# A change to a kernel

A Trainium2 kernel in raw Bass. Each change is traced through the code before it is run; then its result is given, and at the end why.

## The inputs

From the reference program:

~~~python
kernel_name = 'mk_recurrent_d4_jaxref_r8_f28c00'
~~~

The reference program's inputs, by name, type and shape:

~~~text
L0_attn_x: float32 [16, 512, 128]
L0_attn_Wq: float32 [128, 128]
L0_attn_Wk: float32 [128, 128]
L0_attn_Wv: float32 [128, 128]
L0_attn_Wo: float32 [128, 128]
L0_ffn_expert_embeddings: float32 [8, 128]
L0_ffn_first_linear: float32 [8, 256, 128]
L0_ffn_second_linear: float32 [8, 128, 256]
L1_attn_Mq: float32 [128, 512]
L1_attn_Mk: float32 [128, 512]
L1_attn_Mv: float32 [128, 128]
L1_ffn_wqkv: float32 [2, 128, 1536]
L1_ffn_q_scale: float32 [2, 64]
L1_ffn_k_scale: float32 [2, 64]
L1_ffn_wo: float32 [2, 512, 128]
L1_ffn_ln_g: float32 [2, 128]
L1_ffn_ln_b: float32 [2, 128]
L1_ffn_w1: float32 [2, 128, 682]
L1_ffn_b1: float32 [2, 682]
L1_ffn_w2: float32 [2, 341, 128]
L1_ffn_b2: float32 [2, 128]
L2_attn_Wqkv: float32 [384, 128]
L2_attn_bqkv: float32 [384]
L2_attn_Wpre: float32 [16, 16]
L2_attn_Wpost: float32 [16, 16]
L2_attn_Wout: float32 [128, 128]
L2_attn_bout: float32 [128]
L2_ffn_Wg: float32 [8, 128]
L2_ffn_bg: float32 [8]
L2_ffn_W1: float32 [8, 64, 128]
L2_ffn_W2: float32 [8, 128, 64]
L3_attn_W: float32 [128, 384]
L3_ffn_wg_red: float32 [16, 128]
L3_ffn_wg: float32 [8, 16]
L3_ffn_w1: float32 [8, 128, 512]
L3_ffn_b1: float32 [8, 512]
L3_ffn_w2: float32 [8, 512, 128]
L3_ffn_b2: float32 [8, 128]
~~~

## The kernel

This version passes the check below. Parts that the changes do not touch are left out, as marked.

~~~python
import math
from contextlib import ExitStack
import numpy as np
import concourse.bass as bass
from concourse import mybir
F32 = mybir.dt.float32
BF16 = mybir.dt.bfloat16
ALU = mybir.AluOpType
ACT = mybir.ActivationFunctionType
AX = mybir.AxisListType
P = 128
D = 128
T = 512
NC = T // P
# ... lines 15 to 19 left out
class Chain:
    def __init__(self, eng, sem):
        self.eng, self.sem, self.n = eng, sem, 0
    def restart(self):
        self.eng.sem_clear(self.sem)
        self.n = 0
    def __call__(self, ins):
        self.n += 1
        ins.then_inc(self.sem, 1)
        self.eng.wait_ge(self.sem, self.n)
class Rows:
    def __init__(self, nc, ctx, tag, x_dram):
        def sb(name, shape, dt=F32):
            return ctx.enter_context(nc.sbuf_tensor(f"{tag}_{name}", shape, dt))
        def sem(name):
            return nc.alloc_semaphore(f"{tag}_{name}")
        self.nc = nc
        self.x_dram = x_dram.rearrange("b (c p) d -> b p c d", p=P)
# ... lines 38 to 43 left out
        self.xn = sb("xn", [P, NC, D])
        self.xT = sb("xT", [D, T])
# ... lines 46 to 50 left out
        self.xn_ready = sem("xn_ready")
        self.xn_turned = sem("xn_turned")
        self.xT_ready = sem("xT_ready")
    def load(self, sp, b, at):
        sp.wait_ge(self.x_free, b + 1)
        sp.dma_start(self.x[:], self.x_dram[at]).then_inc(self.x_loaded, 16)
    def before_loop(self, dve):
        dve.memset(self.half[:], -0.5).then_inc(self.half_ready, 1)
        dve.memset(self.stats[:], 0.0).then_inc(self.x_free, 1)
    def root(self, pool, b):
        pool.wait_ge(self.half_ready, 1)
        pool.wait_ge(self.var_ready, b + 1)
        pool.tensor_tensor(self.rstd[:], self.var_eps[:], self.half[:], ALU.pow).then_inc(self.rstd_ready, 1)
    def moments_of(self, dve, chain, b):
        dve.wait_ge(self.x_loaded, b * 16 + 16)
        for c in range(NC):
            last = dve.bn_stats(self.stats[:, c, :], self.x[:, c, :])
        chain(last)
        for c in range(NC):
            last = dve.bn_aggr(self.moments[:, c, :], self.stats[:, c, :])
        chain(last)
        dve.tensor_scalar(self.var_eps[:], self.moments[:, :, 1], EPS, None, ALU.add).then_inc(self.var_ready, 1)
    def normalise(self, dve, b):
        dve.wait_ge(self.rstd_ready, b + 1)
        for c in range(NC):
            last = dve.tensor_scalar(self.xn[:, c, :], self.x[:, c, :], self.moments[:, c, 0:1],
                                     self.rstd[:, c:c + 1], ALU.subtract, ALU.mult)
            last.then_inc(self.xn_ready, 1)
        dve.wait_ge(self.xn_ready, b * NC + NC)
        dve.sem_inc(self.x_free, 1)
    def turn(self, pe, bank, ident, b):
        pe.wait_ge(self.xn_ready, b * NC + NC)
        for c in range(NC):
            last = pe.transpose(bank[:, c * P:(c + 1) * P], self.xn[:, c, :], ident[:])
        last.then_inc(self.xn_turned, 1)
# ... lines 86 to 88 left out
def attention_phase(nc, dram, tag, kind, x_dram, s_dram, batches):
    H = 1 if kind == "triu" else 16
    DH = D // H
    U = NC * H
    causal, mixed, triu = kind == "causal", kind == "mixed", kind == "triu"
    with nc.cleanup_on_exit(), ExitStack() as ctx:
        def sb(name, shape, dt=F32):
            return ctx.enter_context(nc.sbuf_tensor(f"{tag}_{name}", shape, dt))
        def sem(name):
            return nc.alloc_semaphore(f"{tag}_{name}")
        def ps(name):
            return ctx.enter_context(nc.psum_tensor(f"{tag}_{name}_ps", [P, 512], F32))
        rows = Rows(nc, ctx, tag, x_dram)
        ident = sb("ident", [P, P])
        n_w = {"causal": 3, "mixed": 5, "triu": 3}[kind]
        w_in = sb("w_in", [D, n_w, D])
        qT, kT = sb("qT", [D, T]), sb("kT", [D, T])
        v = sb("v", [P, NC, H, 32] if causal else [P, NC, D])
        NS = 3 if causal else 2
        probs = sb("probs", [P, NS, T])
        RT = 8 if causal else 2
        probsT = sb("probsT", [P, RT, T])
        neg_max = sb("neg_max", [P, NS])
        row_sum = sb("row_sum", [P, U])
        inv_sum = sb("inv_sum", [P, U])
        o = sb("o", [P, NC, D])
        s_out = sb("s_out", [P, NC, D])
        if not triu:
            w_out = sb("w_out", [D, D])
            oT = sb("oT", [D, T])
# ... lines 119 to 124 left out
        if mixed:
            b_in = sb("b_in", [D, 4])
            b_v = sb("b_v", [P, D])
            b_out = sb("b_out", [P, D])
            cos, sin = sb("cos", [D, T]), sb("sin", [D, T])
            cos_part, sin_part = sb("cos_part", [D, T]), sb("sin_part", [D, T])
            post = sb("post", [P, H, D])
            v_post = sb("v_post", [P, H, NC, D])
# ... lines 133 to 136 left out
        scores_ps = [ps(f"scores{n}") for n in range(NS)]
# ... lines 138 to 142 left out
        weights = sem("weights")
        pads = sem("pads")
        mask_ready = sem("mask_ready")
        projected = sem("projected")
        q_ready, k_ready, v_ready = sem("q_ready"), sem("k_ready"), sem("v_ready")
        v_post_ready = sem("v_post_ready")
        q_head_ready = sem("q_head_ready")
        scores_ready = sem("scores_ready")
        max_ready = sem("max_ready")
        probs_ready = sem("probs_ready")
        probs_turned = sem("probs_turned")
# ... lines 154 to 158 left out
        oT_ready = sem("oT_ready")
        y_ready = sem("y_ready")
        s_ready = sem("s_ready")
        s_stored = sem("s_stored")
        s_free = sem("s_free")
        dve_chain = sem("dve_chain")
        loads = [(ident[:], dram["ident"])]
# ... lines 166 to 177 left out
        SCORE_SCALE = 1.0 / math.sqrt(DH)
        MOMENTS, NORMALISE, TURN = (1, 2, 2) if triu else (U - 24, U - 20, U - 16)
        TURN_BEFORE = (TURN - 8) // H
        NG = U // 4
        s_rows = s_dram.rearrange("b (c p) d -> b p c d", p=P)
        used = (lambda c: (c + 1) * P) if causal else (lambda c: T)
        block = ctx.enter_context(nc.Block())
        @block.sync
        def _(sp):
            for dst, src in loads:
                sp.dma_start(dst, src).then_inc(weights, 16)
            rows.load(sp, 0, 0)
            with sp.Fori(0, batches) as b:
                rows.load(sp, b + 1, (b + 1) % batches)
                sp.wait_ge(s_ready, b + 1)
                sp.dma_start(s_rows[b], s_out[:]).then_inc(s_stored, 16)
                sp.wait_ge(s_stored, b * 16 + 16)
                sp.sem_inc(s_free, 1)
        @block.gpsimd
        def _(pool):
# ... lines 198 to 221 left out
        def _(act):
            def keep_projections(b):
                act.wait_ge(projected, b * 3 + 1)
                act.activation(qT[:], q_ps[:], ACT.Copy,
                               scale=(SCORE_SCALE if triu else 1.0)).then_inc(q_ready, 1)
# ... lines 227 to 239 left out
            with act.Fori(0, batches) as b:
                def exps(u):
                    c, h = divmod(u, H)
                    act.wait_ge(max_ready, b * U + (u + 1))
                    if u >= NS:
                        act.wait_ge(probs_turned, b * U + (u - NS + 1))
                    src = masked[:, u % 2, :] if triu else scores_ps[u % NS][:, 0:used(c)]
                    act.activation(probs[:, u % NS, 0:used(c)], src, ACT.Exp, bias=neg_max[:, u % NS:u % NS + 1],
                                   scale=1.0, accum_out=row_sum[:, u:u + 1]).then_inc(probs_ready, 1)
# ... lines 249 to 271 left out
        def _(dve):
# ... lines 273 to 298 left out
            with dve.Fori(0, batches) as b:
                chain.restart()
                def row_max(u):
# ... lines 302 to 312 left out
                    dve.tensor_reduce(neg_max[:, u % NS:u % NS + 1], src, AX.X, ALU.max,
                                      negate=True).then_inc(max_ready, 1)
# ... lines 315 to 326 left out
                def take_chunk(c):
# ... lines 328 to 330 left out
                    dve.tensor_tensor(o[:, c, :].rearrange("p (h d) -> p h d", h=H),
                                      b_ps[:].rearrange("p (h d) -> p h d", h=H)[:, :, 0:DH],
                                      inv_sum[:, heads].unsqueeze(2).to_broadcast([P, H, DH]),
                                      ALU.mult).then_inc(o_taken, 1)
                def take_unit(u):
# ... lines 336 to 338 left out
                    dst = s_out if triu else o
                    if h == 0:
                        if triu and c == 0:
                            dve.wait_ge(s_free, b + 1)
                        dve.tensor_scalar(dst[:, c, :], out_ps[u % 2][:, 0:D], inv_sum[:, u:u + 1], None,
                                          ALU.mult).then_inc(o_taken, 1)
                    else:
                        dve.wait_ge(o_taken, b * U + u)
                        dve.scalar_tensor_tensor(o[:, c, :], out_ps[u % 2][:, 0:D], inv_sum[:, u:u + 1],
                                                 o[:, c, :], ALU.mult, ALU.add).then_inc(o_taken, 1)
# ... lines 349 to 363 left out
                if mixed:
                    rotate_projections(b + 1)
                    dve.wait_ge(y_ready, b + 1)
                    dve.wait_ge(s_free, b + 1)
                    dve.tensor_tensor(s_out[:], turned_ps[1][:].rearrange("p (c d) -> p c d", c=NC),
                                      b_out[:].unsqueeze(1).to_broadcast([P, NC, D]),
                                      ALU.add).then_inc(s_ready, 1)
                if triu:
                    dve.wait_ge(o_taken, b * U + U)
                    dve.sem_inc(s_ready, 1)
        @block.tensor
        def _(pe):
            pe.wait_ge(weights, 16 * len(loads))
# ... lines 377 to 379 left out
            def project(b):
                pe.wait_ge(rows.xT_ready, b + 1)
                banks = [(0, b_ps), (3, scores_ps[0]), (1, a_ps), (4, scores_ps[1])] if mixed else \
                    [(0, q_ps), (1, k_ps)]
                for n, bank in banks:
                    pe.matmul(bank[:], w_in[:, n, :], rows.xT[:], start=True, stop=True).then_inc(projected, 1)
                for c in range(NC):
                    last = pe.matmul(out_ps[0][:, c * D:(c + 1) * D], rows.xT[:, c * P:(c + 1) * P], w_in[:, 2, :],
                                     start=True, stop=True)
                last.then_inc(projected, 1)
            rows.turn(pe, a_ps, ident, 0)
            project(0)
            with pe.Fori(0, batches) as b:
                pe.wait_ge(k_ready, b + 1)
                if triu:
                    pe.wait_ge(q_ready, b + 1)
                    pe.wait_ge(v_ready, b + 1)
                def scores(u):
# ... lines 398 to 400 left out
                    if u >= NS:
                        pe.wait_ge(probs_ready, b * U + (u - NS + 1))
# ... lines 403 to 406 left out
                    pe.matmul(scores_ps[u % NS][:, 0:used(c)], q, kT[:, 0:used(c)], start=not causal, stop=True,
                              skip_group_check=causal).then_inc(scores_ready, 1)
                def turn_probs(u):
                    c = u // H
                    pe.wait_ge(probs_ready, b * U + (u + 1))
                    if u >= 2:
                        pe.wait_ge(probsT_ready, b * U + (u - 1))
                    for j in range(used(c) // P):
                        last = pe.transpose(turned_ps[u % 2][:, j * P:(j + 1) * P],
                                            probs[:, u % NS, j * P:(j + 1) * P], ident[:])
                    last.then_inc(probs_turned, 1)
                def products(u):
                    c, h = divmod(u, H)
                    pe.wait_ge(probsT_ready, b * U + (u + 1))
                    if u == 0 and mixed:
                        pe.wait_ge(v_ready, b + 1)
                    if u >= 2:
                        pe.wait_ge(o_taken, b * U + (u - 1))
                    if mixed and c == 0:
                        pe.wait_ge(v_post_ready, b * H + (h + 1))
                    dst = out_ps[u % 2][:, 0:D]
# ... lines 428 to 433 left out
                def group_products(n, j):
                    c, four = divmod(n, H // 4)
                    if j == 0:
                        pe.wait_ge(probsT_ready, b * U + (4 * n + 4))
                        if n == 0:
                            pe.wait_ge(v_ready, b + 1)
                        if four == 0 and c >= 2:
                            pe.wait_ge(outT_kept, b * NC + (c - 1))
                    for k in range(4):
                        last = pe.matmul(out_ps[c % 2][32 * k:32 * k + 32, four * P:(four + 1) * P],
                                         v[:, j, 4 * four + k, :],
                                         probsT[:, (4 * n + k) % RT, j * P:(j + 1) * P], start=(j == 0),
# ... lines 446 to 448 left out
                def turn_out(c):
# ... lines 450 to 452 left out
                    if c == TURN_BEFORE:
                        pe.wait_ge(rows.xT_ready, b + 2)
                    for k in range(NC):
                        last = pe.transpose(b_ps[:, k * P:(k + 1) * P], outT[:, k, :], ident[:])
                    last.then_inc(out_turned, 1)
                for i in range(U + (8 if causal else 2)):
                    if i < U:
                        scores(i)
                    if causal:
                        if 2 <= i <= U + 1:
                            turn_probs(i - 2)
                        n, j = divmod(i - 6, 4)
                        if 0 <= n < NG and j <= n // (H // 4):
                            group_products(n, j)
                        if i == U + 5:
                            pe.wait_ge(probs_ready, b * U + U)
                            pe.wait_ge(outT_kept, b * NC + (NC - 1))
                            project(b + 1)
                        if i >= 23 and i % H == 7:
                            turn_out((i - 23) // H)
                    else:
                        if 1 <= i <= U:
                            turn_probs(i - 1)
                        if i >= 2:
                            products(i - 2)
                    if i == TURN:
                        if causal:
                            pe.wait_ge(o_taken, b * NC + TURN_BEFORE)
                        rows.turn(pe, a_ps, ident, b + 1)
                if not causal:
                    pe.wait_ge(o_taken, b * n_taken + (n_taken - 1))
                    project(b + 1)
                pe.wait_ge(o_taken, b * n_taken + n_taken)
                if not triu:
                    for c in range(NC):
                        last = pe.transpose(turned_ps[0][:, c * P:(c + 1) * P], o[:, c, :], ident[:])
                    last.then_inc(o_turned, 1)
                    pe.wait_ge(oT_ready, b + 1)
                    for c in range(NC):
                        last = pe.matmul(turned_ps[1][:, c * D:(c + 1) * D], oT[:, c * P:(c + 1) * P], w_out[:],
# ... lines 493 to 498 stand in the diff
            return ctx.enter_context(nc.sbuf_tensor(f"{tag}_{name}", [P, NC, D], F32))
        def sem(name):
            return nc.alloc_semaphore(f"{tag}_{name}")
        self.x_rows, self.s_rows, self.out_rows = (
            a.rearrange("b (c p) d -> b p c d", p=P) for a in (x_dram, s_dram, out_dram))
        self.x, self.s, self.y, self.e, self.out = sb("gx"), sb("gs"), sb("y"), sb("ge"), sb("gout")
        self.loaded = sem("gate_loaded")
        self.free = sem("gate_free")
        self.neg_abs_ready = sem("neg_abs_ready")
        self.exp_ready = sem("exp_ready")
        self.out_full = sem("out_full")
        self.stored = sem("stored")
        self.out_free = sem("out_free")
    def load(self, sp, b):
        sp.wait_ge(self.free, b + 1)
        sp.dma_start(self.x[:], self.x_rows[b]).then_inc(self.loaded, 16)
        sp.dma_start(self.s[:], self.s_rows[b]).then_inc(self.loaded, 16)
    def exp(self, act, b):
        act.wait_ge(self.neg_abs_ready, b + 1)
        act.activation(self.e[:], self.e[:], ACT.Exp).then_inc(self.exp_ready, 1)
    def finish(self, dve, chain, b):
        self.finish_first(dve, b)
        self.finish_rest(dve, chain, b)
    def finish_first(self, dve, b):
        dve.scalar_tensor_tensor(self.e[:], self.y[:], -1.0, self.y[:], ALU.mult,
                                 ALU.min).then_inc(self.neg_abs_ready, 1)
    def finish_rest(self, dve, chain, b):
        dve.wait_ge(self.loaded, b * 32 + 32)
        chain(dve.tensor_tensor(self.s[:], self.s[:], self.y[:], ALU.mult))
        dve.wait_ge(self.exp_ready, b + 1)
        chain(dve.scalar_tensor_tensor(self.y[:], self.y[:], 0.0, self.e[:], ALU.is_ge, ALU.max))
        dve.tensor_scalar(self.e[:], self.e[:], 1.0, None, ALU.add)
        chain(dve.tensor_tensor(self.s[:], self.s[:], self.y[:], ALU.mult))
        chain(dve.reciprocal(self.e[:], self.e[:]))
        chain(dve.tensor_tensor(self.s[:], self.s[:], self.e[:], ALU.mult))
        dve.wait_ge(self.out_free, b + 1)
        dve.tensor_tensor(self.out[:], self.s[:], self.x[:], ALU.add).then_inc(self.out_full, 1)
        dve.wait_ge(self.out_full, b + 1)
        dve.sem_inc(self.free, 1)
    def before_loop(self, pool):
        pool.sem_inc(self.free, 1)
        pool.sem_inc(self.out_free, 1)
    def store(self, sp, b):
        sp.wait_ge(self.out_full, b + 1)
        sp.dma_start(self.out_rows[b], self.out[:]).then_inc(self.stored, 16)
        sp.wait_ge(self.stored, b * 16 + 16)
        sp.sem_inc(self.out_free, 1)
def experts_phase(nc, dram, tag, kind, x_dram, s_dram, out_dram, batches):
    E = 8
    capacity, lora, top1 = kind == "capacity", kind == "lora", kind == "top1"
    I = {"capacity": 256, "lora": 64, "top1": 512}[kind]
    PAIR = max(1, P // I)
    K = max(1, I // P)
    G = E // PAIR
    CAPACITY = NB * T // E
    GR = 16
    with nc.cleanup_on_exit(), ExitStack() as ctx:
        def sb(name, shape, dt=F32):
            return ctx.enter_context(nc.sbuf_tensor(f"{tag}_{name}", shape, dt))
        def sem(name):
            return nc.alloc_semaphore(f"{tag}_{name}")
        def ps(name):
            return ctx.enter_context(nc.psum_tensor(f"{tag}_{name}_ps", [P, 512], F32))
        rows = Rows(nc, ctx, tag, x_dram)
        gate = Gate(nc, ctx, tag, x_dram, s_dram, out_dram)
        ident = sb("ident", [P, P])
# ... lines 565 to 571 left out
        first = sb("first", [P, NC, E])
# ... lines 573 to 600 left out
        weights = sem("weights")
# ... lines 602 to 612 left out
        dve_chain = sem("dve_chain")
        pre = {"capacity": "L0", "lora": "L2f", "top1": "L3f"}[kind]
        loads = [(ident[:], dram["ident"]), (rank[:], dram["rank"]), (w_gate[:], dram[f"{pre}_w_gate"]),
# ... lines 616 to 621 left out
        TURN = 2
        block = ctx.enter_context(nc.Block())
        @block.sync
        def _(sp):
            for dst, src in loads:
                sp.dma_start(dst, src).then_inc(weights, 16)
            rows.load(sp, 0, 0)
            with sp.Fori(0, batches) as b:
                gate.load(sp, b)
                rows.load(sp, b + 1, (b + 1) % batches)
                gate.store(sp, b)
        @block.gpsimd
        def _(pool):
            gate.before_loop(pool)
            if top1:
                pool.wait_ge(gate_weights, 2)
                pool.tensor_tensor(wg_norm[:], wg_norm[:], wg_half[:], ALU.pow).then_inc(gate_weights, 1)
            rows.root(pool, 0)
            with pool.Fori(0, batches) as b:
                rows.root(pool, b + 1)
        @block.scalar
        def _(act):
            act.wait_ge(weights, 16 * len(loads))
            if top1:
                act.wait_ge(gate_weights, 5)
                act.activation(wg_unitT[:], a_ps[0:GR, 0:E], ACT.Copy).then_inc(gate_weights, 1)
            def keep_next(r):
                act.wait_ge(rows.xn_turned, r + 1)
                act.activation(xT_next[:], a_ps[:], ACT.Copy).then_inc(next_ready, 1)
            def keep_reduced(r):
                act.wait_ge(reduced_done, r + 1)
                act.activation(reducedT[:], gatesT_ps[0:GR, :], ACT.Copy).then_inc(reduced_ready, 1)
            def exp_diff(r):
                act.wait_ge(diff_ready, r + 1)
                act.activation(diff[:], diff[:], ACT.Exp).then_inc(weight_ready, 1)
# ... lines 657 to 661 left out
            with act.Fori(0, batches) as b:
                for g in range(G):
                    if g >= 2:
                        act.wait_ge(y_done, b * E + (g - 1) * PAIR)
                    for k in range(K):
                        n = g * K + k
                        act.wait_ge(hidden_done, b * G * K + (n + 1))
                        bias = b1[:, n:n + 1] if top1 else 0.0
                        act.activation(hidden[:, g % 2, k, :], hidden_ps[n % 2][:], act_fn,
                                       bias=bias).then_inc(hidden_ready, 1)
# ... lines 672 to 679 left out
        def _(dve):
# ... lines 681 to 785 left out
        def _(pe):
# ... lines 787 to 859 left out
def grouped_attention_phase(nc, dram, tag, x_dram, s_dram, batches):
    G, S, W = 8, 8, 64
    R2 = S // 2
    U = R2 * G
# ... lines 864 to 866 left out
        def sb(name, shape, dt=F32):
            return ctx.enter_context(nc.sbuf_tensor(f"{tag}_{name}", shape, dt))
        def sem(name):
            return nc.alloc_semaphore(f"{tag}_{name}")
        def ps(name):
            return ctx.enter_context(nc.psum_tensor(f"{tag}_{name}_ps", [P, 512], F32))
        rows = Rows(nc, ctx, tag, x_dram)
        ident = sb("ident", [P, P])
        wq, wk, wv = sb("wq", [D, S * W]), sb("wk", [D, S, 2, W]), sb("wv", [D, D])
        qT = sb("qT", [P, G, S, T // G])
        kT = sb("kT", [P, G, S, T // G])
        xT_twice = sb("xT_twice", [D, G, 2, T // G])
        v = sb("v", [P, R2, G, 32])
        probs = sb("probs", [P, 2, G, S, T // G])
        neg_max = sb("neg_max", [P, 3])
        col_sum = sb("col_sum", [P, U])
        inv_sum = sb("inv_sum", [P, U])
        outT = sb("outT", [P, 2, T])
        s_out = sb("s_out", [P, NC, D])
        scores_ps = [ps("scores0"), ps("scores1"), ps("scores2")]
# ... lines 887 to 889 left out
        weights = sem("weights")
        pads = sem("pads")
        projected = sem("projected")
        q_kept, k_kept = sem("q_kept"), sem("k_kept")
        twice_ready = sem("twice_ready")
        v_projected, v_ready = sem("v_projected"), sem("v_ready")
        scores_ready, max_ready, probs_ready = sem("scores_ready"), sem("max_ready"), sem("probs_ready")
# ... lines 897 to 899 left out
        s_free, s_stored = sem("s_free"), sem("s_stored")
        dve_chain = sem("dve_chain")
        loads = [(ident[:], dram["ident"]), (wq[:], dram["L1_Mq"]), (wv[:], dram["L1_Mv"])]
        loads += [(wk[:, :, twice, :], dram["L1_Mk"].rearrange("d (s w) -> d s w", s=S)) for twice in range(2)]
        MOMENTS, NORMALISE, TURN = 8, 12, 14
        s_rows = s_dram.rearrange("b (c p) d -> b p c d", p=P)
# ... lines 906 to 908 left out
        block = ctx.enter_context(nc.Block())
        @block.sync
        def _(sp):
            for dst, src in loads:
                sp.dma_start(dst, src).then_inc(weights, 16)
            rows.load(sp, 0, 0)
            with sp.Fori(0, batches) as b:
                rows.load(sp, b + 1, (b + 1) % batches)
                sp.wait_ge(o_taken, b * 2 + 4)
                sp.dma_start(s_rows[b], s_out[:]).then_inc(s_stored, 16)
                sp.wait_ge(s_stored, b * 16 + 16)
                sp.sem_inc(s_free, 1)
        @block.gpsimd
        def _(pool):
            pool.sem_inc(s_free, 1)
            rows.root(pool, 0)
            with pool.Fori(0, batches) as b:
                rows.root(pool, b + 1)
# ... lines 927 to 978 left out
                def keep_v():
                    dve.wait_ge(v_projected, b + 1)
                    for half in range(2):
                        for n in range(2):
                            lo = half * 64
                            src = v_ps[n][lo:lo + 64, :].rearrange("p (g r two d) -> p r g two d", g=4, r=R2, two=2)
                            dve.tensor_copy(v[lo:lo + 64, :, n * 4:n * 4 + 4, 0:DV],
                                            src[:, :, :, half, :]).then_inc(v_ready, 1)
# ... lines 987 to 1044 left out
                def scores(u):
                    r, g = divmod(u, G)
                    if u >= 3:
                        pe.wait_ge(probs_ready, b * U + (u - 2))
                    pe.matmul(scores_ps[u % 3][:], kT[:, g, 2 * r:2 * r + 2, :].rearrange("p a t -> p (a t)"),
                              qT[:, g, :, :].rearrange("p s t -> p (s t)"), start=True,
                              stop=True).then_inc(scores_ready, 1)
                def project_v():
                    pe.wait_ge(o_taken, b * 2 + 2)
                    for g in range(G):
                        last = pe.matmul(v_ps[g // 4][:, (g % 4) * D:(g % 4 + 1) * D],
                                         xT_twice[:, g, :, :].rearrange("p a t -> p (a t)"), wv[:],
                                         start=True, stop=True)
                    last.then_inc(v_projected, 1)
# ... lines 1059 to 1090 left out
def local_transformer_phase(nc, dram, tag, x_dram, s_dram, out_dram, batches):
    L, H, W = 2, 8, 64
    HP = H // 2
    HID = 341
# ... lines 1095 to 1097 left out
    KEYS = P + W
    with nc.cleanup_on_exit(), ExitStack() as ctx:
        def sb(name, shape, dt=F32):
            return ctx.enter_context(nc.sbuf_tensor(f"{tag}_{name}", shape, dt))
        def sem(name):
            return nc.alloc_semaphore(f"{tag}_{name}")
        def ps(name):
            return ctx.enter_context(nc.psum_tensor(f"{tag}_{name}_ps", [P, 512], F32))
        rows = Rows(nc, ctx, tag, x_dram)
        gate = Gate(nc, ctx, tag, x_dram, s_dram, out_dram)
        x = gate.y
        ident, ident16 = sb("ident", [P, P]), sb("ident16", [P, P], BF16)
        band16, band = sb("band16", [P, KEYS], BF16), sb("band", [P, KEYS])
        rotary = sb("rotary", [P, 4, NC, W])
        scale = sb("scale", [P, 2, L, W])
# ... lines 1113 to 1125 left out
        cos_part, sin_part = sb("cos_part", [P, 2, T]), sb("sin_part", [P, 2, T])
        turned_rows = sb("turned_rows", [P, 2, T])
        qT, kT = sb("qT", [P, 2, HP, T]), sb("kT", [P, HP, T])
        v = sb("v", [P, NC, H * W])
        probs = sb("probs", [P, 3, 2, 2 * P])
        probsT = sb("probsT", [P, 2, 4 * P])
        row_max, neg_max = sb("row_max", [P, 3, 2]), sb("neg_max", [P, 3, 2])
        row_sum, inv_sum = sb("row_sum", [P, NC * H]), sb("inv_sum", [P, NC * H])
        neg_one = sb("neg_one", [P, 2])
        oT = sb("oT", [P, 2, 4, P])
# ... lines 1136 to 1139 left out
        mixed = sb("mixed", [P, 3, T])
# ... lines 1141 to 1145 left out
        weights = sem("weights")
# ... lines 1147 to 1154 left out
        scores_ready, max_ready, probs_ready = sem("scores_ready"), sem("max_ready"), sem("probs_ready")
        probs_scaled = sem("probs_scaled")
        probs_turned, probsT_ready, out_ready = sem("probs_turned"), sem("probsT_ready"), sem("out_ready")
        oT_ready = sem("oT_ready")
# ... lines 1159 to 1164 left out
        dve_chain, pool_chain = sem("dve_chain"), sem("pool_chain")
        loads = [(ident[:], dram["ident"]), (band[:], dram["band"]),
                 (rotary[:], dram["L1_rotary"]), (scale[:, 0], dram["L1_q_scale"].partition_broadcast(P)),
                 (scale[:, 1], dram["L1_k_scale"].partition_broadcast(P)),
                 (b2[:], dram["L1_b2"].partition_broadcast(P))]
# ... lines 1170 to 1180 left out
        block = ctx.enter_context(nc.Block())
        @block.sync
        def _(sp):
            for dst, src in loads:
                sp.dma_start(dst, src).then_inc(weights, 16)
            rows.load(sp, 0, 0)
            with sp.Fori(0, batches) as b:
                gate.load(sp, b)
                rows.load(sp, b + 1, (b + 1) % batches)
                gate.store(sp, b)
# ... lines 1191 to 1300 left out
                    def keep_oT(c):
                        act.wait_ge(out_ready, b * L * N_PAIR + (l * N_PAIR + (c + 1) * HP))
                        if c >= 2:
                            act.wait_ge(wo_done, b * L * NC + (l * NC + c - 1))
                        act.activation(oT[:, c % 2].rearrange("p k t -> p (k t)"), o_ps[c % 2][:],
                                       ACT.Copy).then_inc(oT_ready, 1)
# ... lines 1307 to 1326 left out
        def _(dve):
# ... lines 1328 to 1452 left out
        def _(pe):
            pe.wait_ge(weights, 16 * len(loads))
            pe.wait_ge(tables, 2)
            def turn(src):
                for c in range(NC):
                    last = pe.transpose(a_ps[:, c * P:(c + 1) * P], src[:, c, :], ident[:])
                return last
# ... lines 1460 to 1464 left out
            def project(b, l, j):
# ... lines 1466 to 1492 left out
            def up(b, l, k):
                m, ring = HK[k], up_banks[l]
                for j in (2 * k, 2 * k + 1):
# ... lines 1496 to 1498 left out
                    first = (j % 2) * HID + k * P
# ... lines 1500 to 1513 left out
            with pe.Fori(0, batches) as b:
                for l in range(L):
                    if l:
                        pe.wait_ge(x_ready, b * (2 * L - 1) + 2 * l)
                        turn(x).then_inc(x_turned, 1)
# ... lines 1519 to 1523 left out
                    def scores(i):
                        c, hp = divmod(i, HP)
                        lo = 0 if c else W
                        if i >= 3:
                            pe.wait_ge(probs_ready, b * L * N_PAIR + (l * N_PAIR + i - 2))
                        for hh in range(2):
                            dst = score_banks[i % 3][:, hh * KEYS + lo:(hh + 1) * KEYS]
# ... lines 1531 to 1533 left out
                        last.then_inc(scores_ready, 1)
                    def turn_probs(i):
                        c = i // HP
                        pe.wait_ge(probs_scaled, b * L * N_PAIR + (l * N_PAIR + i + 1))
# ... lines 1538 to 1545 left out
                        last.then_inc(probs_turned, 1)
                    def products(i):
                        c, hp = divmod(i, HP)
                        pe.wait_ge(probsT_ready, b * L * N_PAIR + (l * N_PAIR + i + 1))
                        if hp == 0 and c >= 2:
                            pe.wait_ge(oT_ready, b * L * NC + (l * NC + c - 1))
# ... lines 1552 to 1559 left out
                    def project_o(c):
                        pe.wait_ge(oT_ready, b * L * NC + (l * NC + c + 1))
# ... lines 1562 to 1575 left out
                    turn(x).then_inc(x_turned, 1)
# ... lines 1577 to 1586 left out
                    turn(hn).then_inc(hn_turned, 1)
# ... lines 1588 to 1603 left out
def constants():
# ... lines 1605 to 1615 left out
    root = 8.0 ** -0.25
# ... lines 1617 to 1628 left out
    tabs = [np.cos(fr) * sc * 8.0, np.sin(fr) * sc * sign * 8.0, np.cos(fr) / sc, np.sin(fr) / sc * sign]
    out["L1_rotary"] = np.stack(tabs).reshape(4, NC, P, 64).transpose(2, 0, 1, 3).astype(np.float32).copy()
    return out
def layouts(a):
# ... lines 1633 to 1648 left out
    w, bias = a["L2_attn_Wqkv"], a["L2_attn_bqkv"]
    out["L2_w_in"] = np.stack([w[0:128].T, w[128:256].T, w[256:384].T, w[0:128][swap].T, w[128:256][swap].T], axis=1)
    out["L2_b_in"] = np.stack([bias[0:128], bias[0:128][swap], bias[128:256], bias[128:256][swap]], axis=1)
    out["L2_b_v"] = bias[256:384]
    out["L2_pre"] = np.repeat(a["L2_attn_Wpre"].T, 8, axis=0)
    out["L2_post"] = np.repeat(a["L2_attn_Wpost"].T, 8, axis=1)
    out["L2_WoutT"] = a["L2_attn_Wout"].T
    out["L2_attn_bout"] = a["L2_attn_bout"]
# ... lines 1657 to 1666 left out
    out["L3f_w1"] = a["L3_ffn_w1"].transpose(1, 0, 2).reshape(128, 32, 128)
    out["L3f_w2"] = a["L3_ffn_w2"].reshape(32, 128, 128).transpose(1, 0, 2)
    out["L3f_b1"] = a["L3_ffn_b1"].reshape(32, 128).T
    out["L3_ffn_b2"] = a["L3_ffn_b2"]
    return out
def program(nc, dram, x_in, x_out, layers, batches):
    scratch = [nc.dram_tensor(f"x_after_{n}", (batches, T, D), F32, kind="Internal").ap() for n in layers[:-1]]
    xs = [x_in] + scratch + [x_out]
    s = nc.dram_tensor("attention_out", (batches, T, D), F32, kind="Internal").ap()
    for n, layer in enumerate(layers):
        src, dst = xs[n], xs[n + 1]
        if layer == 0:
            attention_phase(nc, dram, "a0", "causal", src, s, batches)
            experts_phase(nc, dram, "f0", "capacity", src, s, dst, batches)
        elif layer == 1:
# ... lines 1682 to 1688 stand in the diff
            experts_phase(nc, dram, "f3", "top1", src, s, dst, batches)
def build(nc, inputs, layers, batches):
    arrays, dram = {}, {}
    host = {**constants(), **layouts(inputs), "x": inputs["L0_attn_x"]}
    for name, a in host.items():
        arrays[f"in_{name}"] = np.ascontiguousarray(a)
        dram[name] = nc.dram_tensor(f"in_{name}", a.shape, mybir.dt.from_np(a.dtype), kind="ExternalInput").ap()
    out = nc.dram_tensor("out", (batches, T, D), F32, kind="ExternalOutput").ap()
    program(nc, dram, dram["x"], out, layers, batches)
    return arrays
def kernel(**inputs):
    import concourse.bacc as bacc
    from concourse.bass_utils import run_bass_kernel_spmd
    nc = bacc.Bacc("TRN2", target_bir_lowering=False, num_devices=1)
# ... lines 1703 to 1706 left out
~~~

## The check

Each version is built for the chip and then run in the instruction-level simulator with its race detector on. The run must end, and the outputs must be finite and agree with the reference within bounds. A version can fail by a data race, a semaphore race, a deadlock, NaN or inf, wrong values, a read of memory that it has not written, or a refusal by the build. The simulator fills memory that was never written with NaN and refuses most reads of bytes that still belong to an earlier tile. The race detector takes semaphore waits and drains, with what follows from them, as order. Queue order serves between TensorE's matmuls and transposes, except in the row-tile case below; on another engine it does not order a compute instruction's write after an earlier compute instruction's read, whatever the distance. It also counts as data races, when nothing orders them, two engines on one PSUM bank and 32-partition quadrant, reads included; two matmuls from different row tiles of one tiling mode into one bank and quadrant; and two Pool instructions in which different Q7 cores both read or both write the same 16 partitions, the cores being counted from each operand's start partition. A wait on an engine's compute instruction covers its earlier compute instructions. Most reads of SBUF or PSUM bytes last written under another tensor's name are refused, padding included.

## Change 1, to the kernel above

~~~diff
--- before.py
+++ after.py
@@ -493,6 +493,345 @@
                                          start=True, stop=True)
                     last.then_inc(y_ready, 1)
                     pe.wait_ge(s_ready, b + 1)
+def mixed_attention_phase(nc, dram, tag, x_dram, s_dram, batches):
+    H, B32, NQ = 16, 32, 4
+    NI = T // B32
+    NG = H // NQ
+    U = NG * NI
+    DH = D // H
+    PV_LAG = 20
+    NS, NPR, NT = 4, 4, 2
+    with nc.cleanup_on_exit(), ExitStack() as ctx:
+        def sb(name, shape, dt=F32):
+            return ctx.enter_context(nc.sbuf_tensor(f"{tag}_{name}", shape, dt))
+        def sem(name):
+            return nc.alloc_semaphore(f"{tag}_{name}")
+        def ps(name):
+            return ctx.enter_context(nc.psum_tensor(f"{tag}_{name}_ps", [P, 512], F32))
+        rows = Rows(nc, ctx, tag, x_dram)
+        ident = sb("ident", [P, P])
+        w_in, w_out = sb("w_in", [D, 5, D]), sb("w_out", [D, D])
+        pre = sb("pre", [D, H])
+        post = sb("post", [P, NG, D])
+        b_in, b_v, b_out = sb("b_in", [D, 4]), sb("b_v", [P, D]), sb("b_out", [P, D])
+        cos, sin = sb("cos", [D, T]), sb("sin", [D, T])
+        cos_part, sin_part = sb("cos_part", [D, T]), sb("sin_part", [D, T])
+        qT, kT = sb("qT", [D, T]), sb("kT", [D, T])
+        q_mixed = sb("q_mixed", [D, 2, NI, NQ, B32])
+        x_copies = sb("x_copies", [D, NI, NQ, B32])
+        v = sb("v", [P, NI, D])
+        v_post = sb("v_post", [P, NG, NI, D])
+        probs = sb("probs", [P, NPR, T])
+        probsT = sb("probsT", [P, NT, NI, T])
+        neg_max = sb("neg_max", [P, NS])
+        row_sum = sb("row_sum", [P, U])
+        inv_sum = sb("inv_sum", [P, U])
+        oT = sb("oT", [D, T])
+        s_out = sb("s_out", [P, NC, D])
+        scores_ps = [ps(f"scores{n}") for n in range(NS)]
+        acc_ps = ps("acc")
+        p_ps = [ps("p0"), ps("p1"), ps("p2")]
+        weights = sem("weights")
+        projected = sem("projected")
+        q_ready, k_parts, k_ready = sem("q_ready"), sem("k_parts"), sem("k_ready")
+        copies_ready = sem("copies_ready")
+        v_projected, v_ready = sem("v_projected"), sem("v_ready")
+        q_mixed_ready, v_post_ready = sem("q_mixed_ready"), sem("v_post_ready")
+        scores_ready, max_ready, probs_ready = sem("scores_ready"), sem("max_ready"), sem("probs_ready")
+        inv_ready, probs_scaled, probs_turned = sem("inv_ready"), sem("probs_scaled"), sem("probs_turned")
+        products_done = sem("products_done")
+        oT_ready, y_ready, s_ready = sem("oT_ready"), sem("y_ready"), sem("s_ready")
+        s_stored, s_free = sem("s_stored"), sem("s_free")
+        dve_chain = sem("dve_chain")
+        loads = [(ident[:], dram["ident"]), (w_in[:], dram["L2_w_in"]), (w_out[:], dram["L2_WoutT"]),
+                 (pre[:], dram["L2_pre"]), (b_in[:], dram["L2_b_in"]),
+                 (b_v[:], dram["L2_b_v"].partition_broadcast(P)),
+                 (b_out[:], dram["L2_attn_bout"].partition_broadcast(P)),
+                 (cos[:], dram["L2_cos"]), (sin[:], dram["L2_sin"])]
+        post_by_quadrant = dram["L2_post"].rearrange("(g a) d -> a g d", a=NQ)
+        loads += [(post[a * B32:(a + 1) * B32], post_by_quadrant[a].partition_broadcast(B32)) for a in range(NQ)]
+        s_rows = s_dram.rearrange("b (c p) d -> b p c d", p=P)
+        MOMENTS, NORMALISE, TURN = 24, 29, 32
+        PROJECT_Q, ROTATE_Q, PROJECT_K, ROTATE_K, PROJECT_V = 35, 38, 40, 42, 44
+        block = ctx.enter_context(nc.Block())
+        @block.sync
+        def _(sp):
+            for dst, src in loads:
+                sp.dma_start(dst, src).then_inc(weights, 16)
+            rows.load(sp, 0, 0)
+            def store(b):
+                sp.wait_ge(s_ready, b + 2)
+                sp.dma_start(s_rows[b], s_out[:]).then_inc(s_stored, 16)
+                sp.wait_ge(s_stored, b * 16 + 16)
+                sp.sem_inc(s_free, 1)
+            with sp.Fori(0, batches - 1) as b:
+                rows.load(sp, b + 1, b + 1)
+                store(b)
+            store(batches - 1)
+        @block.gpsimd
+        def _(pool):
+            pool.sem_inc(s_free, 1)
+            pool.wait_ge(weights, 16 * len(loads))
+            def mix_q(b, g):
+                if g == 0:
+                    pool.wait_ge(q_ready, b + 1)
+                pool.wait_ge(scores_ready, b * U + (g - 1) * NI)
+                for a in range(NQ):
+                    h = g * NQ + a
+                    pool.tensor_tensor(q_mixed[:, g % 2, :, a, :], qT[:].rearrange("f (i q) -> f i q", i=NI),
+                                       pre[:, h:h + 1].unsqueeze(2).to_broadcast([D, NI, B32]),
+                                       ALU.mult).then_inc(q_mixed_ready, 1)
+            def mix_v(b, g):
+                if g == 0:
+                    pool.wait_ge(v_ready, b * 4 + 4)
+                pool.wait_ge(products_done, b * U + (g + 1 - NG) * NI)
+                pool.tensor_tensor(v_post[:, g], v[:], post[:, g:g + 1, :].to_broadcast([P, NI, D]),
+                                   ALU.mult).then_inc(v_post_ready, 1)
+            def mix_q_first(g):
+                if g == 0:
+                    pool.wait_ge(q_ready, 1)
+                for a in range(NQ):
+                    h = g * NQ + a
+                    pool.tensor_tensor(q_mixed[:, g % 2, :, a, :], qT[:].rearrange("f (i q) -> f i q", i=NI),
+                                       pre[:, h:h + 1].unsqueeze(2).to_broadcast([D, NI, B32]),
+                                       ALU.mult).then_inc(q_mixed_ready, 1)
+            def mix_v_first(g):
+                if g == 0:
+                    pool.wait_ge(v_ready, 4)
+                pool.tensor_tensor(v_post[:, g], v[:], post[:, g:g + 1, :].to_broadcast([P, NI, D]),
+                                   ALU.mult).then_inc(v_post_ready, 1)
+            rows.root(pool, 0)
+            mix_q_first(0)
+            mix_q_first(1)
+            for g in range(NG):
+                mix_v_first(g)
+            def body(b, last):
+                mix_q(b, 2)
+                if not last:
+                    rows.root(pool, b + 1)
+                mix_q(b, 3)
+                if not last:
+                    mix_q(b + 1, 0)
+                    mix_v(b + 1, 0)
+                    mix_q(b + 1, 1)
+                    for g in range(1, NG):
+                        mix_v(b + 1, g)
+            with pool.Fori(0, batches - 1) as b:
+                body(b, False)
+            body(batches - 1, True)
+        @block.scalar
+        def _(act):
+            def exps(b, n, first):
+                act.wait_ge(max_ready, b * U + (n + 1))
+                if not first or n >= NPR:
+                    act.wait_ge(probs_turned, b * U + (n - NPR + 1))
+                act.activation(probs[:, n % NPR, :], scores_ps[n % NS][:], ACT.Exp, bias=neg_max[:, n % NS:n % NS + 1],
+                               scale=1.0, accum_out=row_sum[:, n:n + 1]).then_inc(probs_ready, 1)
+            def scale_probs(b, n):
+                act.wait_ge(inv_ready, b * U + (n + 1))
+                act.activation(probs[:, n % NPR, :], probs[:, n % NPR, :], ACT.Copy,
+                               scale=inv_sum[:, n:n + 1]).then_inc(probs_scaled, 1)
+            def copies(b):
+                act.wait_ge(rows.xn_turned, b + 1)
+                act.activation(rows.xT[:], p_ps[2][:], ACT.Copy).then_inc(rows.xT_ready, 1)
+                act.activation(x_copies[:], p_ps[2][:].rearrange("d (i q) -> d i q", i=NI).unsqueeze(2)
+                               .to_broadcast([D, NI, NQ, B32]), ACT.Copy).then_inc(copies_ready, 1)
+            def keep_oT(b):
+                act.wait_ge(products_done, b * U + U)
+                act.activation(oT[:], acc_ps[:], ACT.Copy).then_inc(oT_ready, 1)
+            def step(b, n, first=False):
+                if n < U:
+                    exps(b, n, first)
+                if n >= 1:
+                    scale_probs(b, n - 1)
+            act.sem_inc(oT_ready, 1)
+            copies(0)
+            for n in range(PV_LAG):
+                step(0, n, True)
+            def body(b, last):
+                for n in range(PV_LAG, U + 1):
+                    step(b, n)
+                    if n == TURN + 1 and not last:
+                        copies(b + 1)
+                if not last:
+                    for n in range(PV_LAG):
+                        step(b + 1, n)
+                keep_oT(b)
+            with act.Fori(0, batches - 1) as b:
+                body(b, False)
+            body(batches - 1, True)
+        @block.vector
+        def _(dve):
+            chain = Chain(dve, dve_chain)
+            rows.before_loop(dve)
+            dve.sem_inc(s_ready, 1)
+            dve.wait_ge(weights, 16 * len(loads))
+            def rotate_parts(b, n):
+                plain, swapped = p_ps[0], p_ps[1]
+                dve.wait_ge(projected, b * 4 + 2 * n + 1)
+                dve.scalar_tensor_tensor(cos_part[:], plain[:], b_in[:, 2 * n:2 * n + 1], cos[:], ALU.add, ALU.mult)
+                dve.wait_ge(projected, b * 4 + 2 * n + 2)
+                chain(dve.scalar_tensor_tensor(sin_part[:], swapped[:], b_in[:, 2 * n + 1:2 * n + 2],
+                                               sin[:], ALU.add, ALU.mult))
+            def rotate_q(b, first=False):
+                rotate_parts(b, 0)
+                if not first:
+                    dve.wait_ge(q_mixed_ready, b * H)
+                chain(dve.tensor_tensor(qT[:], cos_part[:], sin_part[:], ALU.add))
+                dve.sem_inc(q_ready, 1)
+            def rotate_k(b):
+                rotate_parts(b, 1)
+                dve.sem_inc(k_parts, 1)
+            def finish_k():
+                dve.tensor_tensor(kT[:], cos_part[:], sin_part[:], ALU.add).then_inc(k_ready, 1)
+            def keep_v(b, m):
+                dve.wait_ge(v_projected, b * 4 + (m + 1))
+                dve.tensor_tensor(v[:, 4 * m:4 * m + 4, :], p_ps[m % 3][:].rearrange("p (i d) -> p i d", i=4),
+                                  b_v[:].unsqueeze(1).to_broadcast([P, 4, D]), ALU.add).then_inc(v_ready, 1)
+            def row_max(b, n, first):
+                dve.wait_ge(scores_ready, b * U + (n + 1))
+                if not first or n >= NS:
+                    dve.wait_ge(probs_ready, b * U + (n - NS + 1))
+                dve.tensor_reduce(neg_max[:, n % NS:n % NS + 1], scores_ps[n % NS][:], AX.X, ALU.max,
+                                  negate=True).then_inc(max_ready, 1)
+            def invert(b, n):
+                dve.wait_ge(probs_ready, b * U + (n + 1))
+                dve.reciprocal(inv_sum[:, n:n + 1], row_sum[:, n:n + 1]).then_inc(inv_ready, 1)
+            def turn_probs(b, n):
+                g, i = divmod(n, NI)
+                dve.wait_ge(probs_scaled, b * U + (n + 1))
+                dve.transpose(probsT[:, g % NT, :, i * B32:(i + 1) * B32],
+                              probs[:, n % NPR, :].rearrange("p (i q) -> p i q", i=NI)).then_inc(probs_turned, 1)
+            def free_probsT(b, g):
+                dve.wait_ge(products_done, b * U + (g - NT + 1) * NI)
+            def keep_y(b):
+                dve.wait_ge(y_ready, b + 1)
+                dve.wait_ge(s_free, b + 1)
+                dve.tensor_tensor(s_out[:], p_ps[2][:].rearrange("p (c d) -> p c d", c=NC),
+                                  b_out[:].unsqueeze(1).to_broadcast([P, NC, D]), ALU.add).then_inc(s_ready, 1)
+            def step(b, n, first=False):
+                if n < U:
+                    row_max(b, n, first)
+                if 1 <= n <= U:
+                    invert(b, n - 1)
+                if n >= 2:
+                    if (n - 2) % NI == 0 and not (first and n - 2 < NT * NI):
+                        free_probsT(b, (n - 2) // NI)
+                    turn_probs(b, n - 2)
+            rows.moments_of(dve, chain, 0)
+            rows.normalise(dve, 0)
+            rotate_q(0, True)
+            rotate_k(0)
+            finish_k()
+            for m in range(4):
+                keep_v(0, m)
+            for n in range(PV_LAG):
+                step(0, n, True)
+            def body(b, last):
+                chain.restart()
+                for n in range(PV_LAG, U + 2):
+                    step(b, n)
+                    if not last:
+                        if n == MOMENTS:
+                            rows.moments_of(dve, chain, b + 1)
+                        if n == NORMALISE:
+                            rows.normalise(dve, b + 1)
+                        if n == ROTATE_Q:
+                            rotate_q(b + 1)
+                        if n == ROTATE_K:
+                            rotate_k(b + 1)
+                        if n >= PROJECT_V + 2 and n < PROJECT_V + 6:
+                            keep_v(b + 1, n - PROJECT_V - 2)
+                        if n == U - 1:
+                            finish_k()
+                if not last:
+                    for n in range(PV_LAG):
+                        step(b + 1, n)
+                keep_y(b)
+            with dve.Fori(0, batches - 1) as b:
+                body(b, False)
+            body(batches - 1, True)
+        @block.tensor
+        def _(pe):
+            pe.wait_ge(weights, 16 * len(loads))
+            def turn(b):
+                pe.wait_ge(rows.xn_ready, b * NC + NC)
+                for c in range(NC):
+                    last = pe.transpose(p_ps[2][:, c * P:(c + 1) * P], rows.xn[:, c, :], ident[:])
+                last.then_inc(rows.xn_turned, 1)
+            def project(b, n):
+                pe.wait_ge(rows.xT_ready, b + 1)
+                if n:
+                    pe.wait_ge(q_ready, b + 1)
+                for m, w in enumerate(((0, 3), (1, 4))[n]):
+                    pe.matmul(p_ps[m][:], w_in[:, w, :], rows.xT[:], start=True, stop=True).then_inc(projected, 1)
+            def project_v(b, m):
+                if m == 0:
+                    pe.wait_ge(copies_ready, b + 1)
+                    pe.wait_ge(k_parts, b + 1)
+                if m == 3:
+                    pe.wait_ge(v_ready, b * 4 + 1)
+                for j in range(4):
+                    i = 4 * m + j
+                    last = pe.matmul(p_ps[m % 3][:, j * D:(j + 1) * D], x_copies[:, i].rearrange("d a q -> d (a q)"),
+                                     w_in[:, 2, :], start=True, stop=True)
+                last.then_inc(v_projected, 1)
+            def scores(b, n, first=False):
+                g, i = divmod(n, NI)
+                if n == 0:
+                    pe.wait_ge(k_ready, b + 1)
+                if i == 0:
+                    pe.wait_ge(q_mixed_ready, b * H + (g + 1) * NQ)
+                if not first or n >= NS:
+                    pe.wait_ge(probs_ready, b * U + (n - NS + 1))
+                pe.matmul(scores_ps[n % NS][:], q_mixed[:, g % 2, i].rearrange("f a q -> f (a q)"), kT[:],
+                          start=True, stop=True).then_inc(scores_ready, 1)
+            def products(b, p):
+                g, i = divmod(p, NI)
+                if i == 0:
+                    pe.wait_ge(probs_turned, b * U + (g + 1) * NI)
+                    pe.wait_ge(v_post_ready, b * NG + (g + 1))
+                if p == 0:
+                    pe.wait_ge(oT_ready, b + 1)
+                pe.matmul(acc_ps[:], v_post[:, g, i, :], probsT[:, g % NT, i, :], start=(p == 0),
+                          stop=(p == U - 1)).then_inc(products_done, 1)
+            def finish(b, last):
+                pe.wait_ge(oT_ready, b + 2)
+                if not last:
+                    pe.wait_ge(v_ready, b * 4 + 8)
+                for c in range(NC):
+                    last = pe.matmul(p_ps[2][:, c * D:(c + 1) * D], oT[:, c * P:(c + 1) * P], w_out[:],
+                                     start=True, stop=True)
+                last.then_inc(y_ready, 1)
+            turn(0)
+            project(0, 0)
+            project(0, 1)
+            for m in range(4):
+                project_v(0, m)
+            for n in range(PV_LAG):
+                scores(0, n, True)
+            def body(b, last):
+                for n in range(PV_LAG, U):
+                    scores(b, n)
+                    products(b, n - PV_LAG)
+                    if not last:
+                        if n == TURN:
+                            pe.wait_ge(s_ready, b + 1)
+                            turn(b + 1)
+                        if n == PROJECT_Q:
+                            project(b + 1, 0)
+                        if n == PROJECT_K:
+                            project(b + 1, 1)
+                        if PROJECT_V <= n < PROJECT_V + 4:
+                            project_v(b + 1, n - PROJECT_V)
+                for n in range(PV_LAG):
+                    if not last:
+                        scores(b + 1, n)
+                    products(b, n + U - PV_LAG)
+                finish(b, last)
+            with pe.Fori(0, batches - 1) as b:
+                body(b, False)
+            body(batches - 1, True)
 class Gate:
     def __init__(self, nc, ctx, tag, x_dram, s_dram, out_dram):
         def sb(name):
@@ -1682,7 +2021,7 @@
             grouped_attention_phase(nc, dram, "a1", src, s, batches)
             local_transformer_phase(nc, dram, "f1", src, s, dst, batches)
         elif layer == 2:
-            attention_phase(nc, dram, "a2", "mixed", src, s, batches)
+            mixed_attention_phase(nc, dram, "a2", src, s, batches)
             experts_phase(nc, dram, "f2", "lora", src, s, dst, batches)
         else:
             attention_phase(nc, dram, "a3", "triu", src, s, batches)
~~~

### Trace

1. Hunk 1 adds `mixed_attention_phase`. Its PSUM is `scores_ps` ×4, `acc_ps` and `p_ps` ×3. Its SBUF rings are `q_mixed` (2), `probs` (4), `probsT` (2) and `neg_max` (4). Work is 64 units a batch, with products 20 units behind scores. Hunk 2 calls it for layer 2.

2. Space. PSUM takes 4+1+3 = 8 banks, exactly all. SBUF bytes per partition: `probsT` 65536, `v_post` 32768, `q_mixed` 16384, and 8192 each for `x_copies`, `v`, `probs` and the four tables together. The rest is near 30 KB. About 165 KiB against 208 fits.

3. Arithmetic. Unit (g, i) puts four heads × 32 queries on partitions and 512 keys on columns. `dve.transpose` works on 32×32 blocks, as the Trainium skill's VectorE page says of this engine's transpose. So `probsT[:, g % NT, j, i*32+q]` holds key j*32+kk on partition a*32+kk. `x_copies` repeats each 32-token block four times, so `v[a*32+kk, i]` is token i*32+kk, and `post` holds head g*4+a on quadrant a. The product contracts over heads and keys. Both transpose operands are [128,16,32] in SBUF, fp32. The skill does not say how many dims the instruction takes.

4. Is the score scale lost? `exps` uses `scale=1.0`, as before, and `root = 8.0 ** -0.25` in `constants` squares to 1/sqrt(8) when it is in both q and k. The table lines are left out, but the old mixed path also passed 1.0. `w_in` order (0,3),(1,4) agrees with the `b_in` columns 2n, 2n+1.

5. `scores_ps` and `neg_max`. Scores n waits for `probs_ready` n-3, so exp n-4 has read the bank. `row_max` waits for `scores_ready`, and exp waits for `max_ready`. No two engines share a bank at once. `scale_probs` rereads what the same engine wrote; it waits for `inv_ready`, and `invert` waited for `probs_ready` n+1, which closes that read after write.

6. `probs` and `probsT`. Exp n waits for `probs_turned` n-3. Group 2 turns at step 34 wait for `products_done` 16; group 3 at step 50 waits for 32. Products p = 15 is issued at PE n = 35, after `scores(35)`, which needs exp 31, which needs turn 27. The vector engine made that turn at step 29, so no cycle. For group 3, p = 31 at n = 51 needs exp 47 and turn 43 (step 45), also earlier.

7. Tail. `step(b+1, 2)` waits for `products_done` b*64+48, met by p = 47 at tail n = 3; `scores(b+1,3)` before it needs only exp 63 of b. At tail n = 4, p = 48 needs `probs_turned` 64, given by step 65 before the tail. `step(b+1,18)` waits for all 64 products; p = 63 follows `scores(b+1,19)`, which needs exp 16, turn 12 (step 14). All are behind the waiting step.

8. Prologue. `first` drops waits for n < 4 and for the first two `probsT` groups. Body 0 begins at n = 20, whose first release is group 2 with count 16. The scalar tail ends with scale 18, and the body begins with scale 19: nothing is skipped.

9. `q_mixed`. `mix_q(b,2)` waits for `scores_ready` 16, group 3 for 32, `mix_q(b+1,0)` for 48, `mix_q(b+1,1)` for 64. Each is the last reader of the slot. PE asks `q_mixed_ready` b*16+4(g+1). Pool sits in `rows.root(b+1)` before group 3 until the moments at vector n = 24, well before PE n = 48. This closes.

10. `qT`, `v`, `v_post`. `rotate_q(b+1)` waits for `q_mixed_ready` (b+1)*16, so all mixes of b have read `qT`. Could `keep_v(b+1)` overwrite `v` while Pool still mixes b? `mix_v(b,*)` precede `mix_q(b,3)` on Pool, and that same wait covers them. `mix_v(b+1,g)` waits for products b*64+(g+1)*16, the last reader of that slice.

11. `kT`, `cos_part`. `finish_k` runs after `step(63)`, whose `row_max` waited for `scores_ready` of unit 63, so `kT` is free. `finish_k` reads `cos_part` without a chain; the next write in `rotate_q` comes after `row_max` of later scores, and those scores waited for `k_ready`. Ordered.

12. `p_ps[2]` has many users. `turn(b+1)` waits for `s_ready` b+1 (initial 1 plus `keep_y(b-1)`). `keep_v(b,2)` precedes the vector work behind `xn_ready`. `project_v` m = 0 waits for `copies_ready`. `finish` waits for `v_ready` b*4+8, all four of b+1, and `keep_y` reads after `y_ready`.

13. `p_ps[0]`, `p_ps[1]`. `project(.,1)` waits for `q_ready`, `project_v` m = 0 for `k_parts`, m = 3 for `v_ready` b*4+1. `project(b+1,0)` follows `turn`, which waited for `xn_ready`, behind every `keep_v(b)`. The prefetch order is n = 24, 29, 32, 33, 35, 38, 40, 42, 44, 46; each wait points to an earlier place.

14. `acc_ps`, `oT`. `start` is set only at p = 0, and all 64 products lie in one body. `products(b+1,0)` waits for `oT_ready` b+2, i.e. after `keep_oT(b)`. `keep_oT(b+1)` waits for products issued after `finish(b)` on PE, so `oT` has been read.

15. `xT` and `x_copies` are rewritten after `xn_turned`, raised by a PE instruction later than all their readers. `xn` is rewritten after `projected`, which follows its transposes through `xT_ready`. `stats` and `moments` are chained, and `rstd` is protected by `var_ready`.

16. Counts shared by two sources. `s_ready` and `oT_ready` take one early increment from their own engine. `s_free` takes Pool's 1, then SP's after `s_stored`, which itself follows `keep_y`. No wait can be met by the wrong one. `chain.restart` runs with no increment pending, as every `chain()` waits. The last body skips every prefetch on all five queues: SP loads b+1 only within `batches - 1`.

17. Weighing. No fault found. The riskiest new access is `probsT` rewritten by the vector engine while PE may read it, closed by `dve.wait_ge(products_done, b * U + (g - NT + 1) * NI)`. What remains is the builder's view of the 3-D fp32 transpose and the left-out table lines. The forecast is a pass.

Verdict before the run: it passes the check (chance of passing: 82 in 100).

### Result

The version passed the check. It also gave the right result on a Trainium2 chip.

## Why change 1 passed

A near version failed with a data race:

~~~text
PsumBankConflict: PSUM bank conflict (core 0): PE WRITE(a2_scores3_ps) and the earlier Activation READ(a2_scores3_ps) both use PSUM bank 3, partitions 0-31, and nothing orders them: the earlier instruction is Activation instruction #4461 and engine PE is only synchronized with Activation instructions through #4460.
Prior Instruction I-7349 : ACT Activation wait:S[a2_probs_turned]>=R[Activation_tmp_7317] out=[dt.float32@a2_probs_set+1536:[[2048, 128], [1, 512]], dt.float32@a2_row_sum_set+63:[[64, 128], [1, 1]]] in=[dt.float32@a2_scores3_ps_set:[[512, 128], [1, 512]], dt.float32@a2_neg_max_set+3:[[4, 128], [1, 1]], 1, 0] func=ActivationFunctionType.Exp  update:S[a2_probs_ready]++1
[cut]
~~~

From that version to this one (the hunks that bear on the fault; 5 others are left out):

~~~diff
--- before.py
+++ after.py
@@ -777,5 +777,5 @@
                                      w_in[:, 2, :], start=True, stop=True)
                 last.then_inc(v_projected, 1)
-            def scores(b, n):
+            def scores(b, n, first=False):
                 g, i = divmod(n, NI)
                 if n == 0:
@@ -783,5 +783,5 @@
                 if i == 0:
                     pe.wait_ge(q_mixed_ready, b * H + (g + 1) * NQ)
-                if n >= NS:
+                if not first or n >= NS:
                     pe.wait_ge(probs_ready, b * U + (n - NS + 1))
                 pe.matmul(scores_ps[n % NS][:], q_mixed[:, g % 2, i].rearrange("f a q -> f (a q)"), kT[:],
@@ -810,5 +810,5 @@
                 project_v(0, m)
             for n in range(PV_LAG):
-                scores(0, n)
+                scores(0, n, True)
             def body(b, last):
                 for n in range(PV_LAG, U):
~~~

The riskiest place is the batch seam. PE's tail issues `scores(b + 1, n)` for n = 0 to 3 into the four `scores_ps` banks while the scalar engine may still be reading unit 63 of batch b (the `k_ready` wait in `scores(b + 1, 0)` already orders units 60 to 62, since `finish_k` follows `turn_probs` of unit 61). The guard is `if not first or n >= NS:` before `pe.wait_ge(probs_ready, b * U + (n - NS + 1))`. With b+1 and n = 3 the count is (b+1)*64 + 0, which means exp 63 of batch b has finished. Only `scores(0, n, True)` drops the wait, for n below 4 in the first batch, when the banks have no earlier reader.

The near version tested `if n >= NS:` alone, so every batch dropped those waits. Its message shows an Activation Exp reading `a2_scores3_ps` with accumulator `a2_row_sum_set+63`, so unit 63, slot 3. PE was synchronized only through #4460, one short of that Exp, #4461. The message does not print PE's unit; it is likely `scores(b + 1, 3)`, the unguarded write to bank 3.

The deciding rule is that two engines on one PSUM bank and quadrant need an order. The race detector enforces it, and the Trainium skill's PSUM page calls such an overlap a hardware error. The same guard in `row_max` and `exps` keeps the corresponding waits for `neg_max` and `probs`; no run isolates those.

The trace in hindsight. The forecast was right. Steps 5, 7 and 8 decided it: step 7 runs `scores(b+1,3)` and states that it "needs only exp 63 of b", the order the near version lacked, and step 8 sees that the dropped waits belong to the prologue.

Step 7 is false in "needs exp 16, turn 12 (step 14)": the count is 19-3 = 16, so exp 15, whose count 12 means turn 11, made at step 13. Step 2 is false in "near 30 KB": the remaining tensors whose declarations are printed come to 19,552 bytes, and `rows.x`, declared in left-out lines, would bring that to about 21,600.

Step 4 rested partly on the left-out table lines. The result settles that doubt and the one over the 3-D transpose in step 3.

To carry over. When a loop prefetches the next batch's first units into rotating PSUM banks, check that a guard such as `n >= NS` skips the wait only in the true prologue or where another wait already orders those units, and count the first NS units of a later batch against the previous batch's last readers.
